# Four graph neural network layers over 4096 nodes with dense adjacency

A Trainium2 kernel in raw Bass, and a series of changes to it. Each change is traced through the code, then its result is given.

The kernel keeps node features `x` in SBUF as 32 blocks of 128 rows and runs layer 0's attention, then four dense aggregations over eight chunks of 512 nodes. Each engine has its own program: the sync engine loads adjacency rows and stores results, TensorE does scores, aggregations and small products into PSUM, ScalarE does exponentials, casts and PSUM evacuations, VectorE does masking, normalisation and hyperbolic maps, and GpSimd takes powers and low fp16 parts. Features are split into fp16 high and low parts, held in `h_a` and in `h_c`, which shares the bytes of `stage`. Counting semaphores order the engines, and drains separate dependent instructions on one engine. The tables `QUARTERS`, `QUARTERS_3`, `W_AFTER`, `T_AFTER` and `V_AFTER` fix where TensorE places its small products among the aggregation matmuls.

## The inputs

The reference program's inputs, by name, type and shape:

~~~text
x: float32 [4096, 128]
adj: float32 [4096, 4096]
L0_gnn_t: float32 []
L0_gnn_alpha: float32 []
L0_gnn_beta: float32 []
L1_gnn_kernel: float32 [128, 128]
L1_gnn_bias: float32 [128]
L1_gnn_beta: float32 [4096]
L2_gnn_W: float32 [128, 128]
L2_gnn_b: float32 [128]
L3_gnn_embed: float32 [128, 128]
L3_gnn_layer: float32 [256, 128]
L3_gnn_embed_bias: float32 [128]
L3_gnn_layer_bias: float32 [128]
~~~

## The kernel

This version passes the check below. Parts that the changes do not touch are left out, as marked.

~~~python
from contextlib import ExitStack
import concourse.bass as bass
from concourse import mybir
F32, F16 = mybir.dt.float32, mybir.dt.float16
U8, U16, F8 = mybir.dt.uint8, mybir.dt.uint16, mybir.dt.float8e4
ALU, ACT = mybir.AluOpType, mybir.ActivationFunctionType
N, D = 4096, 128
P = 128
NB = N // P
NP = NB // 2
BC = 4
NCH = NB // BC
CW = BC * P
HALF = N // 2
HPC = 2 * BC
TPH = HALF // 2 // P
NG = 4
GB = NB // NG
RING = 4
Z_AHEAD = 1
EARLY = 2
CAST_AT = [3 * m + r for m in range(HPC) for r in (1, 2)]
TURN_AT = [3 * m + 2 for m in range(HPC)]
PLACE_AT = [3 * m + 8 for m in range(HPC)]
HD_AT = [8 + 3 * m for m in range(NCH)]
H_SCALE = 4096.0
U_SCALE = 16384.0
A_BYTE = 64.0
A_VALUE = 2.0
E_SHIFT = 10.0
LN_EPS, COS_EPS, EPS = 1e-5, 1e-8, 1e-7
MAX_TANH = 1.0 - 1e-6
QUARTERS = ([(0, q) for q in range(7)] + [(1, q) for q in range(7)] + [(0, 7), (1, 7)]
            + [(c, q) for c in range(2, NCH) for q in range(8)])
QUARTERS_3 = ([(c, q) for q4 in ((0, 1, 2, 3), (4, 5), (6, 7)) for c in (0, 1, 2) for q in q4]
              + [(c, q) for c in range(3, NCH) for q in range(8)])
W_01 = [15, 21, 27, 33, 40, 48, 56, 64]
W_AFTER = (W_01, W_01, [15, 21, 29, 36, 47, 52, 63, 68], [19, 21, 28, 34, 41, 49, 57, 64])
T_AFTER = ([w + 5 for w in W_01], (), [20, 26, 37, 43, 54, 59, 70, 75], ())
V_AFTER = tuple([t + 1 for t in ts] for ts in T_AFTER)
def program(nc, x_in, adj, alpha, beta, l1_kernel, l1_bias, l1_beta, l2_w, l2_b, embed, layer,
            embed_bias, layer_bias, out):
    ctx = ExitStack()
    with ctx:
        def sb(name, shape, dt=F32):
            return ctx.enter_context(nc.sbuf_tensor(name, shape, dt))
        def sem(name):
            return ctx.enter_context(nc.semaphore(name))
        ds = bass.ds
        adj_t = sb("adj_t", [P, NP, N], U16)
        adj_u8 = adj_t[:, :, :].bitcast(U8).rearrange("p c (i t) -> p c i t", t=2)
        adj_f8 = adj_t[:, :, :].bitcast(F8).rearrange("p c (i t) -> p c i t", t=2)
        x = sb("x", [P, NB, D])
        LO, HI = 0, 1
        h_a = sb("h_a", [P, NB, 2, D + 2], F16)
        stage = sb("stage", [P, 2, HALF])
        h_c = stage[:, :, :].rearrange("p a n -> p (a n)").bitcast(F16).rearrange(
# ... lines 58 to 98 left out
        PB = 2 * BC
# ... lines 100 to 103 left out
        ps_s = ctx.enter_context(nc.psum_tensor("ps_s", [P, 4, CW], F32))
        ps_acc = ctx.enter_context(nc.psum_tensor("ps_acc", [P, 2, CW], F32))
        ps_t = ctx.enter_context(nc.psum_tensor("ps_t", [P, 2, CW], F32))
# ... lines 107 to 121 left out
        S = {n: sem(n) for n in names}
# ... lines 123 to 135 left out
        N_PARAMS = 12
        def parts_of(buf):
            return h_c if buf else h_a[:, :, :, 0:D]
        def hd_of(m):
            return hd_f[:, m % 2, :].rearrange("p (b f) -> p b f", f=D)
        def pairs(ap):
            return ap.rearrange("p (c t) f -> p c t f", t=2)
        block = ctx.enter_context(nc.Block())
        @block.sync
        def _(sp):
            for s, n in ((cast_done, 2), (turned, 2), (adj_placed, 2), (exp_done, RING),
                         (elo_done, RING), (e_used, RING), (acc_free, 2), (w_done, 1),
                         (l_split, 1)):
                sp.sem_inc(s, n)
            for n in range(NG):
                sp.dma_start(x[:, GB * n:GB * (n + 1), :].rearrange("p (c t) f -> p c t f", t=2),
                             x_view[:, GB // 2 * n:GB // 2 * (n + 1), :, :]
                             ).then_inc(x_loaded[n], 16)
            with sp.Fori(0, NCH) as i:
                for m in range(HPC):
                    hh, b = m // BC, m % BC
                    sp.wait_ge(cast_done, HPC * i + m + 1)
                    sp.dma_start(stage[:, m % 2, :],
                                 adj_rows[:, ds(2 * i + b // 2, 1), b % 2, hh * HALF:(hh + 1) * HALF]
                                 .rearrange("p a n -> p (a n)")).then_inc(adj_in[m % 2], 16)
            with sp.Fori(0, NCH) as m:
                sp.wait_ge(x_done, m + 1)
                sp.dma_start(out_view[:, ds(2 * m, 2), :, :], pairs(x[:, ds(BC * m, BC), :])
                             ).then_inc(stored, 16)
            sp.wait_ge(stored, 16 * NCH)
        @block.gpsimd
        def _(pool):
# ... lines 168 to 180 left out
            def power(col, e):
                return g.tensor_tensor(col, col, e.broadcast_to(col.shape), ALU.pow)
# ... lines 183 to 185 left out
            def quarter(buf, q):
                return buf[:, 2 * q:2 * q + 2]
            def low_u(q):
                pool.wait_ge(u_hi_ok, q + 1)
                g.tensor_tensor(quarter(u0p, q)[:, :, :, LO, :], quarter(u0f, q),
                                quarter(u0p, q)[:, :, :, HI, :], ALU.subtract).then_inc(u_ok, 1)
            for n in range(NG):
                cols_n = slice(GB * n, GB * (n + 1))
                pool.wait_ge(sq_ok, n + 1)
                g.tensor_tensor(norm0[:, cols_n], sq_h[:, cols_n], half.broadcast_to([P, GB]),
                                ALU.pow).then_inc(norm_ok, 1)
                if n:
                    low_u(2 * n - 2)
                    low_u(2 * n - 1)
                for q in (2 * n, 2 * n + 1):
                    pool.wait_ge(hi_ok, q + 1)
                    dst = h_a[:, BC * q:BC * (q + 1), :, 0:D].rearrange(
                        "p (c t) r f -> p c t r f", t=2)
                    g.tensor_tensor(dst[:, :, :, LO, :], quarter(h0f, q), dst[:, :, :, HI, :],
                                    ALU.subtract).then_inc(split0_ok, 1)
            low_u(NCH - 2)
            low_u(NCH - 1)
            def low_part(s, base):
                pool.wait_ge(ehi_done, base + s + 1)
                g.tensor_tensor(e_parts[:, LO, s % RING, :], ez[:, s % RING, :],
                                e_parts[:, HI, s % RING, :], ALU.subtract).then_inc(elo_done, 1)
            def root_degree(i):
                pool.wait_ge(pow_in, i + 1)
                power(dis[:, ds(BC * i, BC)], neg_half).then_inc(pow_ok, 1)
            with pool.Fori(0, NCH - 1) as i:
                for s in range(NB):
                    low_part(s, NB * i)
                    if s == 20:
                        root_degree(i)
            for s in range(NB):
                low_part(s, NB * (NCH - 1))
                if s == 6:
                    root_degree(NCH - 1)
            pool.wait_ge(pow_in, NCH + 1)
            power(d2, neg_half).then_inc(pow_ok, 1)
            def rstd(at):
                pool.wait_ge(l_stats, at + 1)
                power(ve, neg_half).then_inc(l_rstd, 1)
            def root(src, dst, ready, done, count):
                pool.wait_ge(ready, count)
                g.tensor_tensor(dst, src, half.broadcast_to(dst.shape), ALU.pow).then_inc(done, 1)
            def of_chunk(cols, par):
                return cols[:, BC * par:BC * (par + 1)]
            with pool.Fori(0, NCH) as m:
                rstd(m)
                pool.wait_ge(l_relu, m + 1)
                g.tensor_tensor(x[:, ds(BC * m, BC), :], x[:, ds(BC * m, BC), :],
                                l1_bias_bc.unsqueeze(1).broadcast_to([P, BC, D]), ALU.add
                                ).then_inc(bias_in, 1)
            with pool.Fori(0, NCH) as m:
                rstd(NCH + m)
            def root_h(m, par):
                root(sq_h[:, ds(BC * m, BC)], of_chunk(n_h, par), h_sq_in, n_h_ok, m + 1)
            def root_v(at, par):
                root(of_chunk(v_sq, par), of_chunk(n_v, par), v_sq_in, n_v_ok, at + 1)
            def roots_of_pair(i):
                for par in (0, 1):
                    root_v(2 * i + par, par)
                for par in (0, 1):
                    root(of_chunk(h2_sq, par), of_chunk(n_h2, par), h2_sq_in, n_h2_ok,
                         2 * i + par + 1)
# ... lines 252 to 268 left out
        def _(act):
            a = nc.scalar
            one = lambda v: v.rearrange("(a n) -> a n", a=1).broadcast_to([P, v.shape[0]])
            for dst, src in ((alpha_c, one(alpha)), (beta_c, one(beta)),
# ... lines 273 to 276 left out
                             (eb_bc, one(embed_bias)), (lb_bc, one(layer_bias))):
                act.dma_start(dst, src).then_inc(params_in, 16)
            act.dma_start(l1b.rearrange("p (c t) -> p c t", t=2),
                          l1_beta.rearrange("(c p t) -> p c t", p=P, t=2)).then_inc(params_in, 16)
            def cast_quarter(i, m, r):
                hh, b = m // BC, m % BC
                if r == 0:
                    act.wait_ge(adj_in[m % 2], (HPC // 2 * i + m // 2 + 1) * 16)
                    act.wait_ge(turned, HPC * i + m + 1)
                cut = slice(HALF // 2 * r, HALF // 2 * (r + 1))
                last = a.activation(bytes8[:, m % 2, cut], stage[:, m % 2, cut], ACT.Copy,
                                    scale=A_BYTE,
                                    accum_out=deg_parts[:, ds(BC * i + b, 1), 2 * hh + r])
                if r:
                    last.then_inc(cast_done, 1)
            def cast_half(i, m):
                for r in range(2):
                    cast_quarter(i, m, r)
            def relu_group(n):
                act.wait_ge(scale_ok, n + 1)
                for k in range(GB * n, GB * (n + 1)):
                    last = a.activation(h0f[:, k // 2, k % 2, :], x[:, k, :], ACT.Relu,
                                        bias=nb0[:, k:k + 1], scale=rs0[:, k:k + 1])
                    if k % BC == BC - 1:
                        last.then_inc(relu_ok, 1)
            def put_ut(q):
                act.wait_ge(ut_ps, q + 1)
                a.activation(u_t[:, :, CW * q:CW * (q + 1)],
                             ps_s16[:, q % 4, :].rearrange("p (r i) -> p r i", r=2), ACT.Copy
                             ).then_inc(ut_ok, 1)
            for n in range(NG):
                relu_group(n)
                cast_half(0, n)
            act.wait_ge(params_in, 16 * N_PARAMS)
            a.activation(e_alpha, alpha_c, ACT.Exp, scale=-1.0).then_inc(sig_e, 1)
            put_ut(0)
# ... lines 313 to 323 left out
            def exp_step(s, base):
                act.wait_ge(z_done, base + s + 1)
                act.wait_ge(elo_done, base + s + 1)
                a.activation(ez[:, s % RING, :], ps_s[:, s % RING, :], ACT.Exp, scale=beta_s,
                             bias=shift_c).then_inc(exp_done, 1)
            act.wait_ge(col_ok, 1)
            with act.Fori(0, NCH - 1) as i:
                for s in range(NB):
# ... lines 332 to 335 left out
            for s in range(NB):
                exp_step(s, NB * (NCH - 1))
                if s in HD_AT:
                    m = HD_AT.index(s)
                    if m == 0:
                        act.wait_ge(pow_ok, NCH)
                    act.wait_ge(hd_sum, m + 1)
                    hd = hd_of(m)
                    for b in range(BC):
# ... lines 345 to 347 left out
                    a.activation(h_c[:, BC * m:BC * (m + 1), HI, :], hd, ACT.Copy
                                 ).then_inc(hd_hi, 1)
            def agg_evac(at, par, bank=None):
                act.wait_ge(agg_done, at + 1)
                act.wait_ge(w_done, at + 1)
                a.activation(agg_sb, ps_acc[:, par, :] if bank is None else bank, ACT.Copy,
                             scale=1.0 / (H_SCALE * A_VALUE)).then_inc(agg_out, 1)
            def relu_chunk(m, at):
                act.wait_ge(l_scale, at + 1)
                act.wait_ge(l_split, at + 1)
                for b in range(BC):
                    last = a.activation(hf[:, b, :], x[:, ds(BC * m + b, 1), :]
                                        .rearrange("p a f -> p (a f)"), ACT.Relu,
                                        bias=nb[:, b:b + 1], scale=rs[:, b:b + 1])
                last.then_inc(l_relu, 1)
            def ht_evac(at):
                act.wait_ge(ht_ps, at + 1)
                a.activation(ht_sb, ps_t[:, 0, :], ACT.Copy, scale=1.0 / H_SCALE
                             ).then_inc(ht_out, 1)
# ... lines 367 to 371 left out
            with act.Fori(0, NCH // 2) as i:
                for par in range(2):
                    agg_evac(NCH + 2 * i + par, par)
                    relu_chunk(2 * i + par, NCH + 2 * i + par)
            def squares(src, dst, scale=1.0, ready=None, count=0):
                act.drain()
                if ready is not None:
                    act.wait_ge(ready, count)
                for b in range(BC):
                    last = a.activation(act_junk[:, b, :], src(b), ACT.Square, scale=scale,
                                        accum_out=dst(b))
                return last
            def squares_h(m):
                squares(lambda b: hf[:, b, :], lambda b: sq_h[:, ds(BC * m + b, 1)],
                        scale=1.0 / H_SCALE).then_inc(h_sq_in, 1)
            def prep_evac(m, par):
                act.wait_ge(prep_done, NCH + m + 1)
                a.activation(v0[:, BC * par:BC * (par + 1), :], prep_out2[:, :, 0, :], ACT.Copy
                             ).then_inc(v_out, 1)
                squares(lambda b: prep_out2[:, b, 0, :],
                        lambda b: v_sq[:, BC * par + b:BC * par + b + 1]).then_inc(v_sq_in, 1)
                a.activation(hw[:, ds(BC * m, BC), :], prep_out2[:, :, 1, :], ACT.Copy
                             ).then_inc(hw_out, 1)
            def ln_step(k):
                act.wait_ge(ln_in, k)
                a.activation(at_l, at_u, ACT.Ln).then_inc(ln_out, 1)
            def tanh_step(k, src):
                act.wait_ge(tanh_in, k)
                a.activation(th, src, ACT.Tanh).then_inc(tanh_out, 1)
            def squares_h2(i):
                for par in range(2):
                    squares(lambda b: g_f[:, BC * par + b, :],
                            lambda b: h2_sq[:, BC * par + b:BC * par + b + 1],
                            ready=h2_ok, count=2 * i + par + 1
                            ).then_inc(h2_sq_in, 1)
            agg_evac(2 * NCH, 0)
            relu_chunk(0, 2 * NCH)
            squares_h(0)
            agg_evac(2 * NCH + 1, 1)
            ht_evac(NCH)
            relu_chunk(1, 2 * NCH + 1)
            prep_evac(0, 0)
            squares_h(1)
            with act.Fori(0, NCH // 2 - 1) as i:
                m = 2 * i + 2
                ht_evac(NCH + m - 1)
                prep_evac(m - 1, 1)
                ln_step(2 * i + 1)
                tanh_step(i + 1, n_v)
                agg_evac(2 * NCH + m, 0)
                squares_h2(i)
                ln_step(2 * i + 2)
                agg_evac(2 * NCH + m + 1, 1)
                relu_chunk(m, 2 * NCH + m)
                squares_h(m)
                ht_evac(NCH + m)
                relu_chunk(m + 1, 2 * NCH + m + 1)
                prep_evac(m, 0)
                squares_h(m + 1)
            i = NCH // 2 - 1
            ht_evac(2 * NCH - 1)
            prep_evac(NCH - 1, 1)
            ln_step(2 * i + 1)
            tanh_step(i + 1, n_v)
            squares_h2(i)
            ln_step(2 * i + 2)
            def layer3_pair(i, even_bank):
                for par in range(2):
                    agg_evac(3 * NCH + 2 * i + par, par, even_bank if par == 0 else None)
                    squares(lambda b: w_out2[:, BC * par + b, 1, :],
                            lambda b: a_sq[:, BC * par + b:BC * par + b + 1],
                            ready=w_done, count=3 * NCH + 2 * i + par + 2
                            ).then_inc(a_sq_in, 1)
                tanh_step(NCH // 2 + 2 * i + 1, n_a)
                for par in range(2):
                    squares(lambda b: v0[:, BC * par + b, :],
                            lambda b: v_sq[:, BC * par + b:BC * par + b + 1],
                            ready=v_ok, count=2 * i + par + 1
                            ).then_inc(v_sq_in, 1)
                ln_step(NCH + i + 1)
                tanh_step(NCH // 2 + 2 * i + 2, n_v)
            with act.Fori(0, NCH // 4) as j:
                layer3_pair(2 * j, ps_acc[:, 0, :])
                layer3_pair(2 * j + 1, ps_t[:, 1, :])
        @block.vector
        def _(dve):
            v = nc.vector
            def scale0(n):
                g = slice(GB * n, GB * (n + 1))
                dve.wait_ge(rstd_ok, n + 1)
                v.tensor_scalar(rs0[:, g], rs0[:, g], H_SCALE, None, ALU.mult)
                dve.drain()
                v.scalar_tensor_tensor(nb0[:, g], mv0[:, g, 0], -1.0, rs0[:, g], ALU.mult,
                                       ALU.mult).then_inc(scale_ok, 1)
            for n in range(NG):
                dve.wait_ge(x_loaded[n], 16)
                for k in range(GB):
                    v.bn_stats(st[:, k, :], x[:, GB * n + k, :])
                dve.drain()
                for k in range(GB):
                    v.bn_aggr(mv0[:, GB * n + k, :], st[:, k, :])
                dve.drain()
                v.tensor_scalar(rs0[:, GB * n:GB * (n + 1)], mv0[:, GB * n:GB * (n + 1), 1],
                                LN_EPS, None, ALU.add).then_inc(stats_ok, 1)
                if n:
                    scale0(n - 1)
# ... lines 478 to 510 left out
            def place(m, col, n):
                hh = m // BC
                dve.wait_ge(turned, n + 3)
                v.tensor_copy(adj_t[:, TPH * hh:TPH * (hh + 1), col],
                              ps_t16[:, m % 2, :].bitcast(U16).rearrange("p (c i) -> p c i", i=P)
                              ).then_inc(adj_placed, 1)
            def place_first(m):
                place(m, slice(P * (m % BC), P * (m % BC + 1)), m)
            def x_minus_h(c, blocks):
                v.scalar_tensor_tensor(pairs(x[:, blocks, :]), h0f[:, c, :, :], x_coef,
                                       pairs(x[:, blocks, :]), ALU.mult, ALU.add)
                dve.drain()
# ... lines 523 to 535 left out
            v.reciprocal(sig_c, sig_c)
            v.tensor_scalar(shift_c, shift_c, E_SHIFT, None, ALU.add).then_inc(col_ok, 1)
            dve.drain()
            v.tensor_scalar(sig_h, sig_c, 1.0 / H_SCALE, None, ALU.mult)
# ... lines 540 to 545 left out
            def z_step(s, base, col, chunk):
                if s % NB == 0:
                    dve.wait_ge(adj_placed, HPC * (chunk + 1) + 2)
                dve.wait_ge(s_done, base + s + 1)
                k = s % NB
                v.tensor_tensor(ps_s[:, s % RING, :], ps_s[:, s % RING, :],
                                adj_u8[:, k // 2, col, k % 2], ALU.mult).then_inc(z_done, 1)
            def high_part(s, base):
                dve.wait_ge(exp_done, base + s + RING + 1)
                dve.wait_ge(e_used, base + s + 1)
                v.tensor_copy(e_parts[:, HI, s % RING, :], ez[:, s % RING, :]
                              ).then_inc(ehi_done, 1)
            def att_tail(i):
                dve.wait_ge(e_used, NB * (i + 1) + RING)
                v.reciprocal(rec, att_acc[:, :, D])
                dve.drain()
                v.tensor_scalar(rec, rec, sig_h, None, ALU.mult)
                dve.drain()
                for b in range(BC):
                    xb = x[:, ds(BC * i + b, 1), :].rearrange("p a f -> p (a f)")
                    last = v.scalar_tensor_tensor(xb, att_acc[:, b, 0:D], rec[:, b:b + 1], xb,
                                                  ALU.mult, ALU.add)
                    if b % 2:
                        last.then_inc(acc_free, 1)
            def degrees(i):
                cut = ds(BC * i, BC)
                dve.wait_ge(adj_placed, HPC * (i + 1) + 2)
                v.tensor_reduce(deg[:, cut], deg_parts[:, cut, :], mybir.AxisListType.X,
                                ALU.add)
                dve.drain()
                v.tensor_scalar(deg[:, cut], deg[:, cut], 1.0 / A_BYTE, None, ALU.mult)
                dve.drain()
                v.tensor_scalar(dis[:, cut], deg[:, cut], 1.0, None, ALU.max
                                ).then_inc(pow_in, 1)
            def hd_low(m):
                dve.wait_ge(hd_hi, m + 1)
                dst = h_c[:, BC * m:BC * (m + 1), :, :]
                v.tensor_tensor(dst[:, :, LO, :], hd_of(m), dst[:, :, HI, :], ALU.subtract
                                ).then_inc(hd_ok, 1)
            for s in range(Z_AHEAD):
                z_step(s, 0, slice(0, CW), 0)
            for s in range(EARLY):
                z_step(s + Z_AHEAD, 0, slice(0, CW), 0)
                high_part(s, 0)
            x_minus_h(slice(NP - 2, NP), slice(NB - BC, NB))
            with dve.Fori(0, NCH - 1) as i:
                for s in range(EARLY, NB + EARLY):
                    if s in PLACE_AT:
                        m = PLACE_AT.index(s)
                        place(m, ds(CW * (i + 1) + P * (m % BC), P), HPC * (i + 1) + m)
                    z_s = s + Z_AHEAD
                    z_step(z_s, NB * i, ds(CW * (i + z_s // NB), CW), i + z_s // NB)
                    high_part(s, NB * i)
                    if s == 16:
                        degrees(i)
                    if s == EARLY + 2:
                        x_minus_h(ds(2 * i, 2), ds(BC * i, BC))
                att_tail(i)
            for s in range(EARLY, NB):
                if s + Z_AHEAD < NB:
                    z_step(s + Z_AHEAD, NB * (NCH - 1), slice(CW * (NCH - 1), N), NCH - 1)
                high_part(s, NB * (NCH - 1))
                if s == EARLY:
                    degrees(NCH - 1)
                if s + 1 in HD_AT:
                    m = HD_AT.index(s + 1)
                    hm = h_a[:, BC * m:BC * m + BC, :, 0:D]
                    v.tensor_tensor(hd_of(m), hm[:, :, HI, :], hm[:, :, LO, :], ALU.add
                                    ).then_inc(hd_sum, 1)
                if s - 2 in HD_AT:
                    hd_low(HD_AT.index(s - 2))
            att_tail(NCH - 1)
            for m in range(NCH):
                if HD_AT[m] + 2 >= NB:
                    hd_low(m)
            v.tensor_scalar(d2, deg, 1.0, None, ALU.add).then_inc(pow_in, 1)
            v.tensor_tensor(inv_deg, deg, l1b, ALU.add)
            dve.drain()
            v.reciprocal(inv_deg, inv_deg)
            dve.drain()
            v.tensor_tensor(inv_beta, inv_deg, l1b, ALU.mult)
            dve.drain()
            def update_x(col, src, m):
                for b in range(BC):
                    xb = x[:, ds(BC * m + b, 1), :].rearrange("p a f -> p (a f)")
                    v.scalar_tensor_tensor(xb, src[:, b, :], col[:, ds(BC * m + b, 1)], xb,
                                           ALU.mult, ALU.add)
                dve.drain()
            def norm_stats(m):
                for b in range(BC):
                    v.bn_stats(st[:, b, :], x[:, ds(BC * m + b, 1), :]
                               .rearrange("p a f -> p (a f)"))
                dve.drain()
                for b in range(BC):
                    v.bn_aggr(mv[:, b, :], st[:, b, :])
                dve.drain()
                v.tensor_scalar(ve, mv[:, :, 1], LN_EPS, None, ALU.add).then_inc(l_stats, 1)
            def norm_scale(L, m):
                dve.wait_ge(l_rstd, NCH * L + m + 1)
                if L == 1:
                    v.scalar_tensor_tensor(rs, ve, H_SCALE, d2[:, ds(BC * m, BC)],
                                           ALU.mult, ALU.mult)
                else:
                    v.tensor_scalar(rs, ve, H_SCALE, None, ALU.mult)
                dve.drain()
                v.scalar_tensor_tensor(nb, mv[:, :, 0], -1.0, rs, ALU.mult, ALU.mult
                                       ).then_inc(l_scale, 1)
            def split(dst, src, done):
                v.tensor_copy(dst[:, :, HI, :], src)
                dve.drain()
                v.tensor_tensor(dst[:, :, LO, :], src, dst[:, :, HI, :], ALU.subtract
                                ).then_inc(done, 1)
            def split_h(L, m):
                dve.wait_ge(l_relu, NCH * L + m + 1)
                split(hs if L == 2 else parts_of(L % 2)[:, ds(BC * m, BC), :, :], hf, l_split)
# ... lines 661 to 676 left out
            def atanh_begin(n, factor):
                v.tensor_scalar(at_n, n, EPS, MAX_TANH, ALU.max, ALU.min)
                v.tensor_scalar(n, n, EPS, None, ALU.max)
                dve.drain()
                v.tensor_scalar(at_o, at_n, -1.0, 1.0, ALU.mult, ALU.add)
                dve.drain()
                v.reciprocal(at_o, at_o)
                dve.drain()
                v.scalar_tensor_tensor(at_t, at_n, 2.0, at_o, ALU.mult, ALU.mult)
                dve.drain()
                v.tensor_scalar(at_u, at_t, 1.0, None, ALU.add).then_inc(ln_in, 1)
                dve.drain()
                v.scalar_tensor_tensor(at_w, at_u, -1.0, n, ALU.add, ALU.mult)
                dve.drain()
                v.reciprocal(at_w, at_w)
                dve.drain()
                v.scalar_tensor_tensor(at_w, at_t, 0.5 * factor, at_w, ALU.mult, ALU.mult)
                dve.drain()
            def atanh_end(dst, k):
                dve.wait_ge(ln_out, k)
                v.tensor_tensor(dst, at_l, at_w, ALU.mult)
                dve.drain()
            def dot_with(y, ready, count):
                for par in range(2):
                    dve.wait_ge(ready, count + par + 1)
                    for b in range(BC * par, BC * (par + 1)):
                        v.scalar_tensor_tensor(tmp[:, b % BC, :], v0[:, b, :], 1.0, y,
                                               ALU.mult, ALU.mult, accum_out=v_y[:, b:b + 1])
                    dve.drain()
            def exp_map_add(scale, y2, at, k_tanh):
                dve.wait_ge(n_v_ok, at + 2)
                v.tensor_tensor(n_v, n_v, scale, ALU.mult)
                dve.drain()
                v.tensor_scalar(n_v, n_v, EPS, None, ALU.max).then_inc(tanh_in, 1)
                dve.drain()
                v.reciprocal(th_q, n_v)
# ... lines 713 to 739 left out
            def layer2_x(m):
                dve.wait_ge(w_done, 2 * NCH + m + 2)
                for b in range(BC):
                    v.scalar_tensor_tensor(tmp[:, b, :], w_out[:, b, :],
                                           d2[:, ds(BC * m + b, 1)], l2_b_bc, ALU.mult, ALU.add)
                dve.drain()
                xc = x[:, ds(BC * m, BC), :]
                v.scalar_tensor_tensor(xc, tmp, 0.0, xc, ALU.max, ALU.add)
                dve.drain()
                norm_stats(m)
            def embed_begin(i):
                dve.wait_ge(n_h_ok, 2 * i + 2)
                atanh_begin(n_h, 1.0)
                atanh_end(l_h, 2 * i + 1)
                dot_with(eb_bc, v_out, 2 * i)
                exp_map_add(l_h, y2_embed, 2 * i, i + 1)
                for b in range(PB):
                    v.tensor_scalar(g_f[:, b, :], eb_bc, b_c[:, b:b + 1], None, ALU.mult)
                dve.drain()
                for b in range(PB):
                    last = v.scalar_tensor_tensor(g_f[:, b, :], v0[:, b, :], a_c[:, b:b + 1],
                                                  g_f[:, b, :], ALU.mult, ALU.add)
                    if b % BC == BC - 1:
                        last.then_inc(h2_ok, 1)
            def log_begin(i):
                dve.wait_ge(n_h2_ok, 2 * i + 2)
                atanh_begin(n_h2, H_SCALE)
            def log_end(i):
                atanh_end(l_h, 2 * i + 2)
                for par in range(2):
                    cut = slice(BC * par, BC * (par + 1))
                    v.tensor_tensor(g_f[:, cut, :], g_f[:, cut, :], l_h[:, cut].unsqueeze(2)
                                    .broadcast_to([P, BC, D]), ALU.mult)
                    dve.drain()
                    split(parts_of(0)[:, ds(BC * (2 * i + par), BC), :, :], g_f[:, cut, :],
                          split_g)
            for m in range(2):
                layer2_x(m)
                norm_scale(2, m)
                split_h(2, m)
            with dve.Fori(0, NCH // 2 - 1) as i:
                m = 2 * i + 2
                embed_begin(i)
                layer2_x(m)
                log_begin(i)
                norm_scale(2, m)
                log_end(i)
                split_h(2, m)
                layer2_x(m + 1)
                norm_scale(2, m + 1)
                split_h(2, m + 1)
            embed_begin(NCH // 2 - 1)
            log_begin(NCH // 2 - 1)
            log_end(NCH // 2 - 1)
            with dve.Fori(0, NCH // 2) as i:
                dve.wait_ge(n_a_ok, 2 * i + 2)
                v.tensor_scalar(n_a, n_a, EPS, None, ALU.max).then_inc(tanh_in, 1)
                dve.drain()
                v.reciprocal(r_a, n_a)
                dve.drain()
                v.tensor_tensor(cat_sq, r_a, r_a, ALU.mult)
                dve.drain()
                v.tensor_tensor(cat_sq, cat_sq, a_sq, ALU.mult)
                dve.drain()
                dve.wait_ge(tanh_out, NCH // 2 + 2 * i + 1)
                v.tensor_tensor(tq, th, r_a, ALU.mult)
                v.tensor_tensor(cat_sq, cat_sq, th, ALU.mult)
                dve.drain()
                v.tensor_tensor(cat_sq, cat_sq, th, ALU.mult)
                dve.drain()
                v.tensor_tensor(cat_sq, cat_sq, sq_h[:, ds(PB * i, PB)], ALU.add
                                ).then_inc(cat_sq_in, 1)
                for b in range(PB):
                    last = v.scalar_tensor_tensor(v0[:, b, :], w_out2[:, b, 0, :], tq[:, b:b + 1],
                                                  hw[:, ds(PB * i + b, 1), :]
                                                  .rearrange("p a f -> p (a f)"),
                                                  ALU.mult, ALU.add)
# ... lines 817 to 835 left out
        def _(pe):
            t = nc.tensor
            pe.wait_ge(ident_ok, 10)
            def turn(m, half_no):
                pe.wait_ge(cast_done, half_no + 3)
                pe.wait_ge(adj_placed, half_no + 1)
                src = bytes8[:, m % 2, :].bitcast(F16)
                for c in range(TPH):
                    last = t.transpose(ps_t16[:, m % 2, P * c:P * (c + 1)],
                                       src[:, P * c:P * (c + 1)], ident16[:, :])
                last.then_inc(turned, 1)
            def turn_u(q):
                pe.wait_ge(u_ok, q + 1)
                if q >= 4:
                    pe.wait_ge(ut_ok, q - 3)
                dst = ps_s16[:, q % 4, :].rearrange("p (r i) -> p r i", r=2)
                for k in range(BC * q, BC * (q + 1)):
                    for r in (LO, HI):
                        last = t.transpose(dst[:, r, P * (k % BC):P * (k % BC + 1)],
                                           u0p[:, k // 2, k % 2, r, :], ident16[:, :])
                last.then_inc(ut_ps, 1)
# ... lines 857 to 871 left out
            turn(7, 7)
            pe.wait_ge(ut_ok, NCH)
            def scores(s, base, col):
                pe.wait_ge(exp_done, base + s + 1)
                k = s % NB
                for n, (rj, ri) in enumerate(((HI, HI), (HI, LO), (LO, HI))):
                    last = t.matmul(ps_s[:, s % RING, :], u_t[:, rj, P * k:P * (k + 1)],
                                    u_t[:, ri, col], start=(n == 0), stop=(n == 2))
                last.then_inc(s_done, 1)
            def att_products(s, base, i):
                pe.wait_ge(elo_done, base + s + RING + 1)
                for b in range(BC):
                    if s == 0 and b % 2 == 0:
                        pe.wait_ge(acc_free, 2 * i + b // 2 + 1)
                    for n, (re, rh) in enumerate(((HI, HI), (HI, LO), (LO, HI))):
                        last = t.matmul(att_acc[:, b, 0:D + 1],
                                        e_parts[:, re, s % RING, P * b:P * (b + 1)],
                                        h_a[:, s, rh, 0:D + 1],
                                        start=(s == 0 and n == 0 and b % 2 == 0),
                                        stop=(s == NB - 1 and n == 2),
                                        skip_group_check=True)
                return last
            pe.wait_ge(split0_ok, NCH)
            for s in range(RING):
                scores(s, 0, slice(0, CW))
            with pe.Fori(0, NCH - 1) as i:
                for s in range(NB):
                    if s in TURN_AT:
                        m = TURN_AT.index(s)
                        turn(m, HPC * (i + 1) + m)
                    s_s = s + RING
                    scores(s_s, NB * i, ds(CW * (i + s_s // NB), CW))
                    att_products(s, NB * i, i).then_inc(e_used, 1)
            base = NB * (NCH - 1)
            for s in range(NB):
                if s + RING < NB:
                    scores(s + RING, base, slice(CW * (NCH - 1), N))
                att_products(s, base, NCH - 1).then_inc(e_used, 1)
            pe.wait_ge(params_in, 16 * N_PARAMS)
            def aggregate(L, c, q):
                h = parts_of((L + 1) % 2)
                acc = ps_t[:, 1, :] if L == 3 and c % 4 == 2 else ps_acc[:, c % 2, :]
                if q == 0:
                    if L == 3 and c % 2 == 0 and c:
                        if c > 2:
                            pe.wait_ge(agg_out, NCH * L + c - 3)
                    elif L == 0 and c < 2:
                        pe.wait_ge(acc_free, 2 * NCH + c + 1)
                    else:
                        pe.wait_ge(agg_out, NCH * L + c - 1)
                if c < (3 if L == 3 else 2):
                    ready, n = ((hd_ok, 0), (l_split, 1), (l_split, NCH + 1), (split_g, 0))[L]
                    pe.wait_ge(ready, n + q + 1)
                if L == 2 and q == NB // BC - 1:
                    for b in range(BC):
                        for r in (LO, HI):
                            t.matmul(acc[:, P * b:P * (b + 1)], h[:, BC * c + b, r, :],
                                     ident16x2[:, :], start=False, stop=False,
                                     skip_group_check=True)
                for k in range(BC * q, BC * (q + 1)):
                    for r in (LO, HI):
                        last = t.matmul(acc, h[:, k, r, :],
                                        adj_f8[:, k // 2, CW * c:CW * (c + 1), k % 2],
                                        start=(k == 0 and r == LO),
                                        stop=(k == NB - 1 and r == HI))
                if q == NB // BC - 1:
                    last.then_inc(agg_done, 1)
            def weights(L, m):
                at = NCH * L + m
                pe.wait_ge(agg_out, at + 1)
                if L < 3:
                    if at:
                        pe.wait_ge(l_stats, at)
                    rhs = (ident32, kernel_sb[:, :], w_sb[:, :])[L]
                    for b in range(BC):
                        last = t.matmul(w_out[:, b, :], agg_sb[:, P * b:P * (b + 1)], rhs,
                                        start=True, stop=True)
                else:
                    if m == 0:
                        pe.wait_ge(l_stats, 3 * NCH)
                    elif m == 1:
                        pe.wait_ge(hw_out, NCH)
                    else:
                        pe.wait_ge(v_ok, m - 1)
                    for b in range(BC):
                        last = t.matmul(w_out2[:, BC * (m % 2) + b, :, :],
# ... lines 958 to 960 left out
            def turn_h(L, m):
                pe.wait_ge(l_split, NCH * L + m + 2)
                for b in range(BC):
                    for r in (LO, HI):
                        src = hs[:, b, r, :] if L == 2 else parts_of(0)[:, BC * m + b, r, :]
                        last = t.matmul(ps_t[:, 0, P * b:P * (b + 1)], src, ident16[:, :],
                                        start=(r == LO), stop=(r == HI))
                last.then_inc(ht_ps, 1)
            def prepare(L, m):
                pe.wait_ge(ht_out, NCH * (L // 2) + m + 1)
                for b in range(BC):
                    if L == 0:
                        last = t.matmul(prep_out[:, b, :], ht_sb[:, P * b:P * (b + 1)],
                                        kernel_sb[:, :], start=True, stop=True)
                    else:
                        last = t.matmul(prep_out2[:, b, :, :], ht_sb[:, P * b:P * (b + 1)],
                                        embed_top[:, :, :], start=True, stop=True)
                last.then_inc(prep_done, 1)
            def small_steps(L, idx):
                for steps, after in ((weights, W_AFTER), (turn_h, T_AFTER), (prepare, V_AFTER)):
                    for m, at in enumerate(after[L]):
                        if at == idx:
                            steps(L, m)
# ... lines 984 to 991 left out
_INS = ["x", "adj", "L0_gnn_alpha", "L0_gnn_beta", "L1_gnn_kernel", "L1_gnn_bias", "L1_gnn_beta",
        "L2_gnn_W", "L2_gnn_b", "L3_gnn_embed", "L3_gnn_layer", "L3_gnn_embed_bias",
        "L3_gnn_layer_bias"]
def kernel(**inputs):
# ... lines 996 to 1000 left out
    for n in _INS:
# ... lines 1002 to 1004 left out
        args.append(nc.dram_tensor(f"in_{n}", v.shape, mybir.dt.from_np(v.dtype),
                                   kind="ExternalInput").ap())
    out = nc.dram_tensor("out_0", (N, D), F32, kind="ExternalOutput").ap()
# ... lines 1008 to 1011 left out
~~~

## The check

Each version is built for the chip and then run in the instruction-level simulator with its race detector on. The run must end, and the outputs must be finite and agree with the reference within bounds. A version can fail by a data race (a PSUM bank conflict among them), a semaphore race, a deadlock, NaN or inf, wrong values, a read of memory that it has not written, or a refusal by the build. The simulator fills memory that was never written with NaN and refuses most reads of bytes that still belong to an earlier tile.

## Change 1, to the kernel above

~~~diff
--- before.py
+++ after.py
@@ -410,13 +410,13 @@
             agg_evac(2 * NCH + 1, 1)
             ht_evac(NCH)
             relu_chunk(1, 2 * NCH + 1)
+            squares_h(1)
             prep_evac(0, 0)
-            squares_h(1)
             with act.Fori(0, NCH // 2 - 1) as i:
                 m = 2 * i + 2
                 ht_evac(NCH + m - 1)
+                ln_step(2 * i + 1)
                 prep_evac(m - 1, 1)
-                ln_step(2 * i + 1)
                 tanh_step(i + 1, n_v)
                 agg_evac(2 * NCH + m, 0)
                 squares_h2(i)
@@ -426,12 +426,12 @@
                 squares_h(m)
                 ht_evac(NCH + m)
                 relu_chunk(m + 1, 2 * NCH + m + 1)
+                squares_h(m + 1)
                 prep_evac(m, 0)
-                squares_h(m + 1)
             i = NCH // 2 - 1
             ht_evac(2 * NCH - 1)
+            ln_step(2 * i + 1)
             prep_evac(NCH - 1, 1)
-            ln_step(2 * i + 1)
             tanh_step(i + 1, n_v)
             squares_h2(i)
             ln_step(2 * i + 2)
@@ -764,15 +764,12 @@
             def log_begin(i):
                 dve.wait_ge(n_h2_ok, 2 * i + 2)
                 atanh_begin(n_h2, H_SCALE)
-            def log_end(i):
-                atanh_end(l_h, 2 * i + 2)
-                for par in range(2):
-                    cut = slice(BC * par, BC * (par + 1))
-                    v.tensor_tensor(g_f[:, cut, :], g_f[:, cut, :], l_h[:, cut].unsqueeze(2)
-                                    .broadcast_to([P, BC, D]), ALU.mult)
-                    dve.drain()
-                    split(parts_of(0)[:, ds(BC * (2 * i + par), BC), :, :], g_f[:, cut, :],
-                          split_g)
+            def log_end(i, par):
+                cut = slice(BC * par, BC * (par + 1))
+                v.tensor_tensor(g_f[:, cut, :], g_f[:, cut, :], l_h[:, cut].unsqueeze(2)
+                                .broadcast_to([P, BC, D]), ALU.mult)
+                dve.drain()
+                split(parts_of(0)[:, ds(BC * (2 * i + par), BC), :, :], g_f[:, cut, :], split_g)
             for m in range(2):
                 layer2_x(m)
                 norm_scale(2, m)
@@ -783,14 +780,18 @@
                 layer2_x(m)
                 log_begin(i)
                 norm_scale(2, m)
-                log_end(i)
+                atanh_end(l_h, 2 * i + 2)
                 split_h(2, m)
                 layer2_x(m + 1)
+                log_end(i, 0)
                 norm_scale(2, m + 1)
+                log_end(i, 1)
                 split_h(2, m + 1)
             embed_begin(NCH // 2 - 1)
             log_begin(NCH // 2 - 1)
-            log_end(NCH // 2 - 1)
+            atanh_end(l_h, NCH)
+            log_end(NCH // 2 - 1, 0)
+            log_end(NCH // 2 - 1, 1)
             with dve.Fori(0, NCH // 2) as i:
                 dve.wait_ge(n_a_ok, 2 * i + 2)
                 v.tensor_scalar(n_a, n_a, EPS, None, ALU.max).then_inc(tanh_in, 1)
~~~

The change moves `squares_h` and `ln_step` ahead of `prep_evac` on ScalarE, and splits `log_end` into two per-half calls placed around the second `norm_scale`. Two things are to be checked: whether ScalarE's new order can meet each `ln_in` wait before VectorE needs the `v_out` posted after it, and whether `l_h` and `g_f` stay unchanged from `atanh_end` until both `log_end` calls have read them.

`embed_begin(i)` waits for `n_h_ok` at 2i + 2, posts `ln_in` in `atanh_begin`, waits for `ln_out`, and only then reaches the `v_out` waits of `dot_with`. On ScalarE, `squares_h` of chunks 0 to 2i + 1 precedes `ln_step(2 * i + 1)`, so `h_sq_in` reaches 2i + 2 first. GpSimd's `roots_of_pair(i)` ends with roots that wait on `h2_sq_in`, which ScalarE posts only after `h2_ok`, and `embed_begin(i)` posts `h2_ok` after its `n_h_ok` wait; the pair's `root_h` calls therefore stand before it and its `v_sq_in` waits. `ln_step(2 * i + 1)` stands behind the `prep_evac` that takes `v_out` to 2i + 1, and the `prep_evac` after it supplies 2i + 2.

`atanh_end(l_h, 2 * i + 2)` ends in a drain. From there to `log_end(i, 1)`, `split_h`, `layer2_x(m + 1)` and `norm_scale` write `hs`, `tmp`, `x`, `st`, `mv`, `ve`, `rs` and `nb`. The two `log_end` calls scale blocks 0 to 3 and 4 to 7 of `g_f`; `embed_begin(i + 1)` rewrites `l_h` and `g_f` after both. `split_g` still gets 3 × 2 + 2 = 8 increments in chunk order, matching `aggregate`'s largest wait. In the loop they now come after `layer2_x(m + 1)`. Layer 3's waits up to 4 need `weights(2, 5)`, at index 52 of layer 2. Its first wait for 5, at `(0, 4)`, is its thirteenth entry, while the `weights(2, 7)` that `layer2_x(7)` needs has index 68, which is layer 3's fifth entry.

Verdict: it passes the check.

Result: the version passed the check.

## Change 2, to the kernel above

~~~diff
--- before.py
+++ after.py
@@ -215,7 +215,7 @@
             with pool.Fori(0, NCH - 1) as i:
                 for s in range(NB):
                     low_part(s, NB * i)
-                    if s == 20:
+                    if s == 6:
                         root_degree(i)
             for s in range(NB):
                 low_part(s, NB * (NCH - 1))
@@ -596,7 +596,7 @@
                     z_s = s + Z_AHEAD
                     z_step(z_s, NB * i, ds(CW * (i + z_s // NB), CW), i + z_s // NB)
                     high_part(s, NB * i)
-                    if s == 16:
+                    if s == EARLY:
                         degrees(i)
                     if s == EARLY + 2:
                         x_minus_h(ds(2 * i, 2), ds(BC * i, BC))
@@ -910,16 +910,13 @@
             pe.wait_ge(params_in, 16 * N_PARAMS)
             def aggregate(L, c, q):
                 h = parts_of((L + 1) % 2)
-                acc = ps_t[:, 1, :] if L == 3 and c % 4 == 2 else ps_acc[:, c % 2, :]
+                acc = ps_acc[:, c % 2, :]
                 if q == 0:
-                    if L == 3 and c % 2 == 0 and c:
-                        if c > 2:
-                            pe.wait_ge(agg_out, NCH * L + c - 3)
-                    elif L == 0 and c < 2:
+                    if L == 0 and c < 2:
                         pe.wait_ge(acc_free, 2 * NCH + c + 1)
                     else:
                         pe.wait_ge(agg_out, NCH * L + c - 1)
-                if c < (3 if L == 3 else 2):
+                if c < 2:
                     ready, n = ((hd_ok, 0), (l_split, 1), (l_split, NCH + 1), (split_g, 0))[L]
                     pe.wait_ge(ready, n + q + 1)
                 if L == 2 and q == NB // BC - 1:
~~~

The change computes each looped chunk's degrees and their root earlier, and makes `aggregate` use `ps_acc[:, c % 2, :]` with the common `agg_out` wait in layer 3 too. Two things are to be checked: whether layer 3's `agg_out` waits can be met in the order of `QUARTERS_3`, and whether each layer-3 chunk accumulates in the bank that `layer3_pair` passes to `agg_evac`.

`QUARTERS_3` opens with quarters 0 to 3 of chunks 0, 1 and 2, so `(2, 0)` is its ninth entry and `(0, 7)` its twentieth. For `c` = 1 the common wait `pe.wait_ge(agg_out, NCH * L + c - 1)` asks for 24, which layer 2's last `agg_evac` supplies. For `c` = 2 it asks for 25.

The 25th increment belongs to `agg_evac` number 24, in the first `layer3_pair`, which waits for `agg_done` at 25. `aggregate` posts `agg_done` only at `q == NB // BC - 1`, and for chunk 0 that is entry `(0, 7)`, eleven entries behind the wait in TensorE's own program. TensorE holds at `(2, 0)`, `agg_done` stays at 24, ScalarE cannot evacuate chunk 0, and `agg_out` stays at 24: the circle is closed.

For chunks 2 and 6, `layer3_pair(2 * j + 1, ps_t[:, 1, :])` evacuates `ps_t[:, 1, :]`, while `acc` is now `ps_acc[:, 0, :]`. That second fault would give wrong values, but the deadlock is met first, because chunk 2's first matmul is never issued.

Verdict: it deadlocks.

Result: the version deadlocked.

~~~text
DeadlockException: Deadlock detected!
simulate(): machine quiescent with 46 timeline(s) still parked — deadlock:
  core 0 I-1620: parked on SemWait { wait: SyncWait { sync_type: semaphore, id: 140, ant_name: Some("ht_ps"), wait_mode: sem_ge_imm, wait_value: Some(16), wait_reg: None }, receive_overhead_ns: 8 }
  core 0 I-1622: parked on DeviceAcquire { device: Engine { engine: Activation, component: WAIT_STAGE }, role: OTHER, parts: DeviceParts { mask: 65535, mode: 0 } }
  core 0 I-1623: parked on DeviceAcquire { device: Engine { engine: Activation, component: WAIT_STAGE }, role: OTHER, parts: DeviceParts { mask: 65535, mode: 0 } }
  core 0 I-3330: parked on SemWait { wait: SyncWait { sync_type: semaphore, id: 159, ant_name: Some("ln_out"), wait_mode: sem_ge_imm, wait_value: Some(7), wait_reg: None }, receive_overhead_ns: 7 }
[cut]
~~~

## Change 3, to the kernel above

~~~diff
--- before.py
+++ after.py
@@ -606,7 +606,18 @@
                     z_step(s + Z_AHEAD, NB * (NCH - 1), slice(CW * (NCH - 1), N), NCH - 1)
                 high_part(s, NB * (NCH - 1))
                 if s == EARLY:
-                    degrees(NCH - 1)
+                    dve.wait_ge(cast_done, HPC * NCH + 2)
+                    v.tensor_reduce(deg, deg_parts[:, :, :], mybir.AxisListType.X, ALU.add)
+                    dve.drain()
+                    v.tensor_scalar(deg, deg, 1.0 / A_BYTE, None, ALU.mult)
+                    dve.drain()
+                    v.tensor_scalar(dis, deg, 1.0, None, ALU.max)
+                    v.tensor_scalar(d2, deg, 1.0, None, ALU.add).then_inc(pow_in, 1)
+                    v.tensor_tensor(inv_deg, deg, l1b, ALU.add)
+                    dve.drain()
+                    v.reciprocal(inv_deg, inv_deg)
+                    dve.drain()
+                    v.tensor_tensor(inv_beta, inv_deg, l1b, ALU.mult)
                 if s + 1 in HD_AT:
                     m = HD_AT.index(s + 1)
                     hm = h_a[:, BC * m:BC * m + BC, :, 0:D]
~~~

The change replaces the last `degrees` call with inline full-width computation of `deg`, `dis`, `d2`, `inv_deg` and `inv_beta`, gated on `cast_done`, keeping the later computation. Two things are to be checked: whether `cast_done` at `HPC * NCH + 2` covers every `accum_out` write into `deg_parts`, and whether all columns of `dis` hold the powers from `root_degree` when they are next used.

`cast_done` starts at 2, and each `cast_quarter` with `r` = 1 adds one. Eight chunks of `HPC` = 8 halves make 64, so `HPC * NCH + 2` = 66 needs every half cast. The `r` = 0 quarter stands ahead of its `r` = 1 quarter in ScalarE's strict FIFO, so the `deg_parts` sums are in place and this gate holds.

`root_degree(i)` for `i` = 0 to 6 has raised `dis` columns 0 to 27 to the power -0.5. The new `v.tensor_scalar(dis, deg, 1.0, None, ALU.max)` rewrites all 32 columns with raw degrees. Afterwards `root_degree(NCH - 1)` powers only `dis[:, ds(BC * i, BC)]`, columns 28 to 31.

ScalarE's `act.wait_ge(pow_ok, NCH)` stands before the first `hd` chunk because those features take their factor from these roots. Chunks 0 to 6 now get a degree d instead of d to the -0.5. Features carry `H_SCALE` = 4096, so a normalised value times its degree above 16 exceeds fp16's 65504. The copy into `h_c[:, BC * m:BC * (m + 1), HI, :]`, which is `stage` viewed as `F16`, then stores inf.

Verdict: it produces NaN or inf.

Result: the version produced NaN or inf.

~~~text
NonfiniteError: stage has 10801 nonfinite elements, 16.48101806640625%
~~~
